# A change to a kernel

A Trainium2 kernel in raw Bass. Each change is traced through the code before it is run; then its result is given, and at the end why.

## The inputs

From the reference program:

~~~python
kernel_name = 'mk_macaron_d1_jaxref_r8_93d57e'
_drawn_inputs = setup_inputs
def setup_inputs(seed: int=0):
    np.random.seed(seed)
    _w = jnp.asarray
    def _L0_attn_setup():
        import jax, jax.numpy as jnp
        import numpy as np
        B, L, IN_DIM = (4, 256, 128)
        H, D = (16, 64)
        OUT_DIM = 128
        key = jax.random.key(seed)
        k1, k2, k3 = jax.random.split(key, 3)
        inputs = jax.random.normal(k1, (B, L, IN_DIM), dtype=jnp.float32)
        W_qkv = jax.random.normal(k2, (IN_DIM, 3 * H * D), dtype=jnp.float32) * IN_DIM ** (-0.5)
        W_out = jax.random.normal(k3, (H * D, OUT_DIM), dtype=jnp.float32) * (H * D) ** (-0.5)
        return {'inputs': inputs, 'W_qkv': W_qkv, 'W_out': W_out}
    _L0_attn_in = _L0_attn_setup()
    def _L0_ffn_setup():
        import jax, jax.numpy as jnp
        import numpy as np
        E, K = (8, 4)
        B, S, D = (4, 128, 128)
        H = D * 2 * 4 // 3
        def _swiglu(u, w1, w2, w3):
            h = jnp.einsum('...d,hd->...h', u, w1)
            v = jnp.einsum('...d,hd->...h', u, w2)
            return jnp.einsum('...h,dh->...d', jax.nn.sigmoid(h) * h * v, w3)
        key = jax.random.key(seed)
        ks = jax.random.split(key, 9)
        std = 0.02
        return {'x': jax.random.normal(ks[0], (B, S, D), jnp.float32), 'Wg': jax.random.normal(ks[1], (E, D), jnp.float32) * std, 'routing_bias': jnp.zeros((E,), jnp.float32), 'W1': jax.random.normal(ks[2], (E, H, D), jnp.float32) * std, 'W2': jax.random.normal(ks[3], (E, H, D), jnp.float32) * std, 'W3': jax.random.normal(ks[4], (E, D, H), jnp.float32) * std, 'Ws1': jax.random.normal(ks[5], (H, D), jnp.float32) * std, 'Ws2': jax.random.normal(ks[6], (H, D), jnp.float32) * std, 'Ws3': jax.random.normal(ks[7], (D, H), jnp.float32) * std}
    _L0_ffn_in = _L0_ffn_setup()
    _d = {'L0_attn_inputs': _L0_attn_in['inputs'], 'L0_attn_W_qkv': _L0_attn_in['W_qkv'], 'L0_attn_W_out': _L0_attn_in['W_out'], 'L0_ffn_Wg': _L0_ffn_in['Wg'], 'L0_ffn_routing_bias': _L0_ffn_in['routing_bias'], 'L0_ffn_W1': _L0_ffn_in['W1'], 'L0_ffn_W2': _L0_ffn_in['W2'], 'L0_ffn_W3': _L0_ffn_in['W3'], 'L0_ffn_Ws1': _L0_ffn_in['Ws1'], 'L0_ffn_Ws2': _L0_ffn_in['Ws2'], 'L0_ffn_Ws3': _L0_ffn_in['Ws3']}
    _x0 = _d['L0_attn_inputs']
    _d['L0_attn_inputs'] = jax.random.normal(jax.random.fold_in(jax.random.key(seed), 1), (4, 512, 128), dtype=_x0.dtype)
    del _x0
    return _d
def setup_inputs(seed=0):
    import zlib
    import numpy as np
    out = dict(_drawn_inputs(seed))
    spreads = {'L0_ffn_routing_bias': (0.0, 0.8)}
    factors = {'L0_ffn_Wg': 8.0,
     'L0_ffn_W1': 8.0,
     'L0_ffn_W2': 8.0,
     'L0_ffn_W3': 8.0,
     'L0_ffn_Ws1': 6.105,
     'L0_ffn_Ws2': 6.013,
     'L0_ffn_Ws3': 6.045}
    for name, (base, spread) in spreads.items():
        noise = np.random.default_rng([zlib.crc32(name.encode()), seed]).standard_normal(out[name].shape)
        drawn = base * np.exp(spread * noise) if base else spread * noise
        out[name] = jnp.asarray(drawn.astype(out[name].dtype))
    for name, factor in factors.items():
        out[name] = (out[name] * factor).astype(out[name].dtype)
    return out
~~~

## The kernel

This version passes the check below. Parts that the changes do not touch are left out, as marked.

~~~python
from contextlib import ExitStack
import concourse.bass as bass
from concourse import mybir
F32 = mybir.dt.float32
F32R = mybir.dt.float32r
F16 = mybir.dt.float16
BF16 = mybir.dt.bfloat16
U32 = mybir.dt.uint32
ALU = mybir.AluOpType
ACT = mybir.ActivationFunctionType
AX = mybir.AxisListType
# ... lines 12 to 17 stand in the diff
class Signal:
    def __init__(self, sem):
        self.sem, self.value = sem, 0
class Queue:
    def __init__(self):
        self.steps, self.passed = [], {}
    def wait(self, *tokens):
        for signal, value in tokens:
            if self.passed.get(signal, 0) < value:
                self.passed[signal] = value
                self.steps.append(lambda eng, s=signal.sem, v=value: eng.wait_ge(s, v))
    def do(self, issue, signal=None, by=1):
        if signal is None:
            self.steps.append(issue)
            return None
        self.steps.append(lambda eng: issue(eng).then_inc(signal.sem, by))
        signal.value += by
        return signal, signal.value
    def play(self, eng):
        for step in self.steps:
            step(eng)
class Buffer:
    def __init__(self, tensor):
        self.t, self.free, self.ready = tensor, [], []
class Ring:
    def __init__(self, buffers):
        self.buffers, self.taken = buffers, 0
    def take(self):
        self.taken += 1
        return self.buffers[(self.taken - 1) % len(self.buffers)]
def macaron(nc, x, w_qkv, w_out, w_gate, routing_bias, w1, w2, w3, ws1, ws2, ws3, out, weight_scratch):
    B, L, D = x.shape
    E, HID, _ = w1.shape
    NE = E + 1
    NT = L // P
    INNER = w_out.shape[0]
    HEAD = 64
    PAIRS = INNER // P
    TILES = [(j * P, min(P, HID - j * P)) for j in range((HID + P - 1) // P)]
    NJ = len(TILES)
    assert D == P and L == 512 and NJ == 3 and 2 * HEAD == P
    with ExitStack() as ctx:
        def sb(name, shape, dt=F32):
            return ctx.enter_context(nc.sbuf_tensor(name, shape, dt))
        def bank(name):
            return Buffer(ctx.enter_context(nc.psum_tensor(name, [P, 512], F32)))
        def signal(name):
            return Signal(ctx.enter_context(nc.semaphore(name)))
        w1h, w1l = sb("w1h", [P, NE, HID], F32R), sb("w1l", [P, NE, HID], F32R)
        w2h, w2l = sb("w2h", [P, NE, HID], F32R), sb("w2l", [P, NE, HID], F32R)
        w3h, w3l = sb("w3h", [P, NE, NJ, D], F32R), sb("w3l", [P, NE, NJ, D], F32R)
        wqkvh, wqkvl = sb("wqkvh", [P, 3 * INNER], F32R), sb("wqkvl", [P, 3 * INNER], F32R)
        woh, wol = sb("woh", [P, PAIRS, D], F32R), sb("wol", [P, PAIRS, D], F32R)
# ... lines 71 to 83 left out
        xs = sb("xs", [P, B * NT, D])
        xs_ready = [[] for _ in range(B)]
        xn = Buffer(sb("xn", [P, NT, D]))
        stats = sb("stats", [P, NT, 6])
# ... lines 88 to 94 stand in the diff
                       .rearrange("p (t i j) -> p t i j", t=NT, i=E) for k in range(2)]
        rank = sb("rank", [P, NT, E])
        shifted = sb("shifted", [P, NT, E])
        expo = sb("expo", [P, NT, E])
        chosen = sb("chosen", [P, NT, E])
        total = sb("total", [P, NT])
        inv_total = sb("inv_total", [P, NT])
# ... lines 102 to 113 stand in the diff
        pTh = Ring([Buffer(sb(f"pTh{i}", [P, 512], F16)) for i in range(3)])
        pTl = Ring([Buffer(sb(f"pTl{i}", [P, 512], F16)) for i in range(3)])
        neg_max = sb("neg_max", [P, 2, NT, 2])
# ... lines 117 to 119 left out
        attn = Buffer(sb("attn", [P, NT, P]))
        aTh, aTl = Buffer(sb("aTh", [P, L], F32R)), Buffer(sb("aTl", [P, L], F32R))
        raw12 = [vh.t[:, :, :].rearrange("p t n -> p (t n)")[:, i * 1536:(i + 1) * 1536].bitcast(F32)
                 .rearrange("p (w j d) -> p w j d", w=2, j=3) for i in range(2)]
        raw3 = [vl.t[:, :, :].rearrange("p t n -> p (t n)")[:, i * 1024:i * 1024 + 2 * HID].bitcast(F32)
# ... lines 125 to 132 stand in the diff
        raw_w_in = [signal(f"raw_w_in{i}") for i in range(2)]
        route_stored = signal("route_stored")
        wide_in = [signal(f"wide_in{i}") for i in range(2)]
        stored = signal("stored")
# ... lines 137 to 142 stand in the diff
        gate_done = signal("gate_done")
        qk_done = signal("qk_done")
        v_done = signal("v_done")
        scores_done = signal("scores_done")
# ... lines 147 to 153 stand in the diff
        dve_glu = signal("dve_glu")
        dve_acc = signal("dve_acc")
        dve_small = signal("dve_small")
        dve_max = signal("dve_max")
        SP, POOL, PE, ACTQ, DVE = Queue(), Queue(), Queue(), Queue(), Queue()
        def f32(ap):
            return ap.bitcast(F32)
        chunk_of = lambda t, b: t[b].rearrange("(t p) d -> p t d", p=P)
        x_tok = [SP.do(lambda e, b=b: e.dma_start(xs[:, b * NT:(b + 1) * NT, :], chunk_of(x, b)), x_in[b], 16)
                 for b in range(1)]
        wg_raw = attn.t[0:E, 0, :]
        SP.do(lambda e: e.dma_start(wg_raw, w_gate), small_in, 16)
        small_tok = SP.do(lambda e: e.dma_start(bias_b[:, :], routing_bias.rearrange("(a n) -> a n", a=1)
                                                .broadcast_to([P, E])), small_in, 16)
        raw_free = [[], []]
        raw_ready = {}
        def load_expert(n):
            i = n % 2
            SP.wait(*raw_free[i])
            srcs = [ws1, ws2] if n == 0 else [w1[n - 1], w2[n - 1]]
            for k, src in enumerate(srcs):
                SP.do(lambda e, k=k, src=src: e.dma_start(
                    raw12[i][:, k, 0:2, :], src[0:2 * P, :].rearrange("(j p) d -> p j d", p=P)), raw_in[i], 16)
                SP.do(lambda e, k=k, src=src: e.dma_start(raw12[i][0:HID - 2 * P, k, 2, :], src[2 * P:HID, :]),
                      raw_in[i], 16)
            raw_ready[n] = SP.do(lambda e: e.dma_start(raw3[i], ws3 if n == 0 else w3[n - 1]), raw_in[i], 16)
        raw_w_free = [[], []]
        wide_weights = [(w_qkv[:, c * 512:(c + 1) * 512], wqkvh[:, c * 512:(c + 1) * 512],
                         wqkvl[:, c * 512:(c + 1) * 512]) for c in range(3 * INNER // 512)]
        wide_weights += [(w_out.rearrange("(k p) d -> p k d", p=P)[:, 4 * c:4 * c + 4, :],
                          woh[:, 4 * c:4 * c + 4, :], wol[:, 4 * c:4 * c + 4, :]) for c in range(PAIRS // 4)]
        attn_weights = []
        def load_attention_weight(c):
            src, high, low = wide_weights[c]
            i = c % 2
            raw = raw_w[i] if c < 3 * INNER // 512 else raw_w[i].rearrange("p (k d) -> p k d", k=4)
            SP.wait(*raw_w_free[i])
            tok = SP.do(lambda e: e.dma_start(raw, src), raw_w_in[i], 16)
            POOL.wait(tok)
            tok = POOL.do(lambda e: e.tensor_copy(high, raw), pool_split)
            POOL.wait(tok)
            tok = POOL.do(lambda e: e.tensor_tensor(low, raw, f32(high), ALU.subtract), pool_split)
            raw_w_free[i] = [tok]
            attn_weights.append(tok)
        POOL.do(lambda e: e.memset(ident[:, :], 0.0), consts_made)
        POOL.do(lambda e: e.memset(causal[:, :], 0.0), consts_made)
        POOL.do(lambda e: e.memset(earlier[:, :, :], 1.0), consts_made)
        tok = POOL.do(lambda e: e.memset(neg_half[:, :], -0.5), consts_made)
        POOL.wait(tok)
        tok = POOL.do(lambda e: e.affine_select(out=ident[:, :], in_=ident[:, :], compare_op=ALU.not_equal, fill=1.0,
                                                base=0, pattern=[[-1, P]], channel_multiplier=1), consts_made)
        POOL.do(lambda e: e.affine_select(out=causal[:, :], in_=causal[:, :], compare_op=ALU.is_ge, fill=MASKED,
                                          base=0, pattern=[[-1, P]], channel_multiplier=1), consts_made)
        POOL.do(lambda e: e.affine_select(out=earlier[:, :, :], in_=earlier[:, :, :], compare_op=ALU.is_gt, fill=0.0,
                                          base=0, pattern=[[1, E], [-1, E]], channel_multiplier=0), consts_made)
        POOL.wait(tok)
        consts = POOL.do(lambda e: e.tensor_copy(ident_b[:, :], ident[:, :]), consts_made)
        bk = banks.take()
        PE.wait(consts, small_tok)
        tok = PE.do(lambda e: e.transpose(bk.t[:, 0:E], wg_raw, ident[0:E, 0:E]), turned)
        attn.free = [tok]
        ACTQ.wait(tok)
        tok = ACTQ.do(lambda e: e.activation(wgh[:, :], bk.t[:, 0:E], ACT.Copy), act_high)
        DVE.wait(tok)
        gate_weights = DVE.do(lambda e: e.tensor_tensor(wgl[:, :], bk.t[:, 0:E], f32(wgh[:, :]), ALU.subtract), dve_low)
        bk.free = [gate_weights]
        def split_bank(src, high, low, after, scale=None):
            ACTQ.wait(*after)
# ... lines 222 to 231 left out
        def prepare_expert(n):
            i = n % 2
            PE.wait(raw_ready[n])
            ready = []
            for k, (high, low) in enumerate(((w1h, w1l), (w2h, w2l))):
                bk = banks.take()
                PE.wait(*bk.free)
# ... lines 239 to 245 left out
            PE.wait(*bk.free)
            for j, (h0, m) in enumerate(TILES):
                tok = PE.do(lambda e, j=j, h0=h0, m=m, bk=bk: e.transpose(
                    bk.t[0:m, j * D:(j + 1) * D], raw3[i][:, h0:h0 + m], ident[:, :]),
                    turned if j == NJ - 1 else None)
            raw_free[i] = [tok]
            m = TILES[-1][1]
            both = split_bank(bk.t[:, 0:2 * D], w3h[:, n, 0:2, :].rearrange("p j d -> p (j d)"),
                              w3l[:, n, 0:2, :].rearrange("p j d -> p (j d)"), [tok])
            DVE.wait(both[0])
            tail = split_bank(bk.t[0:m, 2 * D:3 * D], w3h[0:m, n, 2, :], w3l[0:m, n, 2, :], [tok, both[1]])
            bk.free = tail
            expert_ready[n] = ready + both + tail
        def three_pass(ps, high, low, mhigh, mlow, signal=None, first=True, last=True):
            PE.do(lambda e: e.matmul(ps, high, mhigh, start=first, stop=False))
            PE.do(lambda e: e.matmul(ps, high, mlow, start=False, stop=False))
            return PE.do(lambda e: e.matmul(ps, low, mhigh, start=False, stop=last), signal)
        def layer_norm(b, halves):
            rows = [xs[:, b * NT + t, :] for t in range(NT)]
            DVE.wait(*xs_ready[b])
            for t in range(NT):
                tok = DVE.do(lambda e, t=t: e.bn_stats(stats[:, t, :], rows[t]), dve_small)
            DVE.wait(tok)
            for t in range(NT):
                tok = DVE.do(lambda e, t=t: e.bn_aggr(moments[:, t, :], stats[:, t, :]), dve_small)
            DVE.wait(tok)
            tok = DVE.do(lambda e: e.tensor_scalar(var_eps[:, :], moments[:, :, 1], LN_EPS, None, ALU.add), dve_small)
            POOL.wait(tok, consts)
            tok = POOL.do(lambda e: e.tensor_tensor(rstd[:, :], var_eps[:, :], neg_half[:, :], ALU.pow), pool_small)
            DVE.wait(tok, *xn.free)
            for t in range(NT):
                tok = DVE.do(lambda e, t=t: e.tensor_scalar(xn.t[:, t, :], rows[t], moments[:, t, 0:1],
                                                            rstd[:, t:t + 1], ALU.subtract, ALU.mult), dve_small)
            yield
            bk = banks.take()
            PE.wait(tok, *bk.free)
            for t in range(NT):
                tok = PE.do(lambda e, t=t: e.transpose(bk.t[:, t * P:(t + 1) * P], xn.t[:, t, :], ident[:, :]),
                            turned if t == NT - 1 else None)
            xn.free = [tok]
            xh, xl = halves
            ACTQ.wait(*xh.free)
            DVE.wait(*xl.free)
            bk.free = split_bank(bk.t[:, :], xh.t[:, :], xl.t[:, :], [tok])
            xh.ready = xl.ready = bk.free
        scratch_ready = {}
        def router(c, b, xh, xl):
            bk = banks.take()
            PE.wait(*bk.free, *xh.ready, gate_weights)
            for t in range(NT):
                s = slice(t * P, (t + 1) * P)
                tok = three_pass(bk.t[:, t * E:(t + 1) * E], xh.t[:, s], xl.t[:, s], wgh[:, :], wgl[:, :],
                                 gate_done if t == NT - 1 else None)
            rows_i = lambda a: a[:, :, :].unsqueeze(3).broadcast_to([P, NT, E, E])
            rows_j = lambda a: a[:, :, :].unsqueeze(2).broadcast_to([P, NT, E, E])
            over = lambda a: a[:, :].unsqueeze(2).broadcast_to([P, NT, E])
            def small(issue, *waits):
                DVE.wait(*waits)
                return DVE.do(issue, dve_small)
            tok = small(lambda e: e.tensor_tensor(gate[:, :, :], bk.t[:, 0:NT * E].rearrange("p (t n) -> p t n", t=NT),
                                                  bias_b[:, :].unsqueeze(1).broadcast_to([P, NT, E]), ALU.add),
                        tok, small_tok)
            bk.free = [tok]
            t_top = small(lambda e: e.tensor_reduce(top[:, :], gate[:, :, :], AX.X, ALU.max), tok)
            small(lambda e: e.tensor_tensor(beats, rows_j(gate), rows_i(gate), ALU.is_gt))
            tok = small(lambda e: e.tensor_tensor(ties, rows_j(gate), rows_i(gate), ALU.is_equal))
            t_shift = small(lambda e: e.tensor_tensor(shifted[:, :, :], gate[:, :, :], over(top), ALU.subtract), t_top)
            tok = small(lambda e: e.tensor_tensor(ties, ties,
                                                  earlier[:, :, :].unsqueeze(1).broadcast_to([P, NT, E, E]), ALU.mult),
                        tok, consts)
            ACTQ.wait(t_shift)
            t_exp = ACTQ.do(lambda e: e.activation(expo[:, :, :], shifted[:, :, :], ACT.Exp), act_exp)
            tok = small(lambda e: e.tensor_tensor(beats, beats, ties, ALU.add), tok)
            tok = small(lambda e: e.tensor_reduce(rank[:, :, :], beats, AX.X, ALU.add), tok)
            tok = small(lambda e: e.scalar_tensor_tensor(chosen[:, :, :], rank[:, :, :], float(TOP_K), expo[:, :, :],
# ... lines 321 to 327 stand in the diff
            PE.wait(tok, *bt.free)
            tok = PE.do(lambda e: e.transpose(bt.t[0:NT * E, 0:P], route.t[:, :, :].rearrange("p t n -> p (t n)"),
                                              ident[:, :]), turned)
            route.free = [tok]
# ... lines 332 to 334 left out
            SP.wait(tok)
            tok = SP.do(lambda e: e.dma_start(weight_scratch[c], routeT.t[:, :]), route_stored, 16)
            routeT.free = [tok]
            scratch_ready[c] = tok
        def widen(c, e_n):
            n = wide.taken % 2
            buf = wide.take()
            SP.wait(scratch_ready[c], *buf.free)
            src = weight_scratch[c].rearrange("(t n) p -> n t p", t=NT)[e_n:e_n + 1].broadcast_to([P, NT, P])
            buf.ready = [SP.do(lambda e: e.dma_start(buf.t[:, :, :], src), wide_in[n], 16)]
            return buf
        def feed_forward(c, b, xh, xl, prepare):
            work = [(n, j) for n in range(NE) for j in range(NJ)]
            tiles = {}
            if prepare:
# ... lines 350 to 356 stand in the diff
                b1, b2 = banks.take(), banks.take()
                PE.wait(*b1.free, *xh.ready, *expert_ready[n])
                t1 = three_pass(b1.t[0:m, :], w1h[:, n, h0:h0 + m], w1l[:, n, h0:h0 + m], xh.t[:, :], xl.t[:, :],
                                hidden_done)
# ... lines 361 to 373 stand in the diff
                tl = POOL.do(lambda e: e.tensor_tensor(gl.t[0:m, :], g.t[0:m, :], f32(gh.t[0:m, :]), ALU.subtract),
                             pool_split)
                g.free = [th, tl]
                tiles[i] = (gh, gl, [th, tl])
            def down(i):
                n, j = work[i]
                m = TILES[j][1]
# ... lines 381 to 405 stand in the diff
            for i in range(len(work) + LAG):
                if i < len(work):
                    n, j = work[i]
                    if j == 0 and n + 1 < NE and prepare:
                        prepare_expert(n + 1)
# ... lines 411 to 416 stand in the diff
                    wides[n + 1] = widen(c, n)
# ... lines 418 to 423 stand in the diff
            for t in range(NT):
                tok = PE.do(lambda e, t=t: e.transpose(bk.t[:, t * P:(t + 1) * P], acc.t[:, t * P:(t + 1) * P],
                                                       ident[:, :]), turned if t == NT - 1 else None)
            acc.free = [tok]
            add_to_stream(b, bk, tok)
        def add_to_stream(b, bk, tok):
            rows = xs[:, b * NT:(b + 1) * NT, :].rearrange("p t d -> p (t d)")
            DVE.wait(tok)
            tok = DVE.do(lambda e: e.tensor_tensor(rows, rows, bk.t[:, :], ALU.add), dve_acc)
            bk.free = [tok]
            xs_ready[b] = [tok]
        def value_range():
            DVE.wait(*attn_weights)
            tok = DVE.do(lambda e: e.tensor_reduce(v_max[:, :], f32(wqkvh[:, 2 * INNER:3 * INNER]), AX.X, ALU.max,
                                                   apply_absolute_value=True), dve_small)
            POOL.wait(tok)
            tok = POOL.do(lambda e: e.partition_all_reduce(v_top[:, :], v_max[:, :], P, bass.bass_isa.ReduceOp.max),
                          pool_small)
            DVE.wait(tok)
            tok = DVE.do(lambda e: e.tensor_scalar(v_max[:, :], v_top[:, :], 2.0 ** -100, 2.0 ** 100, ALU.max,
                                                   ALU.min), dve_small)
            DVE.wait(tok)
            tok = DVE.do(lambda e: e.tensor_scalar(v_pow[:, :].bitcast(U32), v_max[:, :].bitcast(U32), 0x7F800000,
                                                   None, ALU.bitwise_and), dve_small)
            DVE.wait(tok)
            tok = DVE.do(lambda e: e.reciprocal(v_inv[:, :], v_pow[:, :]), dve_small)
            DVE.wait(tok)
            DVE.do(lambda e: e.tensor_scalar(v_scale[:, :], v_inv[:, :], 8.0, None, ALU.mult), dve_small)
            return DVE.do(lambda e: e.tensor_scalar(pv_scale[:, :], v_inv[:, :], 8.0, P_SCALE, ALU.mult, ALU.mult),
                          dve_small)
        UNITS = [[(0, 3)], [(0, 2), (0, 0)], [(1, 3)], [(1, 2), (1, 0)], [(0, 1), (1, 1)]]
        SEGS = []
        for unit in UNITS:
            at, segs = 0, []
            for head, qt in unit:
                segs.append((head, qt, at))
                at += (qt + 1) * P
            SEGS.append(segs)
        NU = len(UNITS)
        def attention(b, xh, xl, scale_tok):
            qk_ready, scored, probs_of, turned_of, o_last = {}, {}, {}, {}, {}
            def project_v(t, half):
# ... lines 466 to 468 left out
                bk = banks.take()
                PE.wait(*bk.free, *xh.ready, *attn_weights)
                tok = three_pass(bk.t[:, :], xh.t[:, s], xl.t[:, s], wqkvh[:, wide_cols], wqkvl[:, wide_cols], v_done)
                ACTQ.wait(scale_tok, *vh.free)
                DVE.wait(scale_tok, *vl.free)
                bk.free = split_bank(bk.t[:, :], vh.t[:, t, cols], vl.t[:, t, cols], [tok], v_scale[:, 0:1])
                return bk.free
            def project_qk(p):
                bufs = qk[p % 2]
                ready = []
                for k in range(2):
                    cols = slice(k * INNER + p * P, k * INNER + (p + 1) * P)
                    high, low = bufs[2 * k], bufs[2 * k + 1]
                    bk = banks.take()
                    PE.wait(*bk.free, *xh.ready, *attn_weights)
                    tok = three_pass(bk.t[:, :], wqkvh[:, cols], wqkvl[:, cols], xh.t[:, :], xl.t[:, :], qk_done)
                    ACTQ.wait(*high.free)
# ... lines 486 to 490 left out
            def scores(n):
                p, u = divmod(n, NU)
                qh, ql, kh, kl = qk[p % 2]
                bk = banks.take()
                PE.wait(*bk.free, *qk_ready[p], consts)
                first_head, tok = SEGS[u][0][0], None
                for head, qt, at in SEGS[u]:
                    if head != first_head:
                        PE.wait(tok)
                    rows = slice(head * HEAD, (head + 1) * HEAD)
                    q, keys = slice(qt * P, (qt + 1) * P), slice(0, (qt + 1) * P)
                    three_pass(bk.t[:, at:at + (qt + 1) * P], qh.t[rows, q], ql.t[rows, q],
                               kh.t[rows, keys], kl.t[rows, keys], last=False)
                    tok = PE.do(lambda e, a=at + qt * P: e.matmul(bk.t[:, a:a + P], ident_b[:, :], causal[:, :],
# ... lines 505 to 508 left out
            def maxima(n):
                p, u = divmod(n, NU)
                bk, tok = scored[n]
                DVE.wait(tok)
                for head, qt, at in SEGS[u]:
                    tok = DVE.do(lambda e, h=head, q=qt, at=at: e.tensor_reduce(
                        neg_max[:, p % 2, q, h:h + 1], bk.t[:, at:at + (q + 1) * P], AX.X, ALU.max, negate=True),
                        dve_max)
                scored[n] = (bk, tok)
            def exponentials(n):
                p, u = divmod(n, NU)
                bk, tok = scored.pop(n)
                par = p % 2
                pr = probs.take()
                ACTQ.wait(tok, *pr.free)
                if u == 0:
                    ACTQ.wait(*sums_free[par])
                for head, qt, at in SEGS[u]:
                    tok = ACTQ.do(lambda e, h=head, q=qt, at=at: e.activation(
                        pr.t[:, at:at + (q + 1) * P], bk.t[:, at:at + (q + 1) * P], ACT.Exp,
                        bias=neg_max[:, par, q, h:h + 1], accum_out=row_sum[:, par, q, h:h + 1]), act_exp)
                bk.free = [tok]
                probs_of[n] = (pr, tok)
                exp_of_pair[p] = tok
            def turn(n):
                u = n % NU
                pr, tok = probs_of.pop(n)
                cols = sum((qt + 1) * P for _, qt, _ in SEGS[u])
                bk = banks.take()
                PE.wait(tok, *bk.free)
                for k in range(cols // P):
                    tok = PE.do(lambda e, k=k: e.transpose(bk.t[:, k * P:(k + 1) * P], pr.t[:, k * P:(k + 1) * P],
# ... lines 541 to 543 left out
            def split_turned(n):
                bk, cols, tok = turned_of[n]
                th, tl = pTh.take(), pTl.take()
                ACTQ.wait(*th.free)
                DVE.wait(*tl.free)
                bk.free = split_bank(bk.t[:, 0:cols], th.t[:, 0:cols], tl.t[:, 0:cols], [tok], P_SCALE)
                turned_of[n] = (th, tl, bk.free)
# ... lines 551 to 557 stand in the diff
                for head, qt, at in SEGS[u]:
                    dst = o.t[:, (qt * 2 + head) * HEAD:(qt * 2 + head + 1) * HEAD]
                    dims = slice(p * P + head * HEAD, p * P + (head + 1) * HEAD)
                    for kt in range(qt + 1):
                        blk = slice(at + kt * P, at + (kt + 1) * P)
                        tok = three_pass(dst, th.t[:, blk], tl.t[:, blk], vh.t[:, kt, dims], vl.t[:, kt, dims],
                                         pv_done if kt == qt else None, first=kt == 0, last=kt == qt)
                th.free = tl.free = [tok]
# ... lines 566 to 572 stand in the diff
                sums_free[par] = [tok]
                DVE.wait(tok)
                tok = DVE.do(lambda e: e.reciprocal(inv_sum[:, par], scaled_sum[:, par]), dve_small)
                DVE.wait(tok, o_last[p], *attn.free)
                tok = DVE.do(lambda e: e.tensor_tensor(
                    attn.t[:, :, :].rearrange("p q (h d) -> p (q h) d", h=2),
                    o.t[:, :].rearrange("p (s d) -> p s d", d=HEAD),
                    inv_sum[:, par].rearrange("p q h -> p (q h)").unsqueeze(2).broadcast_to([P, NT * 2, HEAD]),
                    ALU.mult), dve_acc)
                o.free = attn.ready = [tok]
            def turn_heads(p):
                bk = banks.take()
                PE.wait(*attn.ready, *bk.free)
                for t in range(NT):
                    tok = PE.do(lambda e, t=t: e.transpose(bk.t[:, t * P:(t + 1) * P], attn.t[:, t, :], ident[:, :]),
                                turned if t == NT - 1 else None)
                attn.free = [tok]
                ACTQ.wait(*aTh.free)
                DVE.wait(*aTl.free)
                bk.free = split_bank(bk.t[:, :], aTh.t[:, :], aTl.t[:, :], [tok])
                aTh.ready = bk.free
# ... lines 594 to 601 stand in the diff
            v_ready = []
            exp_of_pair = {}
            TURN_LAG, PV_LAG, HEADS_LAG, OUT_LAG, QK_AT = 2, 4, 5, 6, 2
            project_qk(0)
# ... lines 606 to 625 stand in the diff
                        divide((n - PV_LAG) // NU)
                m = n - HEADS_LAG
                if m >= 0 and m % NU == NU - 1 and m < LAST:
                    turn_heads(m // NU)
                m = n - OUT_LAG
                if m >= 0 and m % NU == NU - 1 and m < LAST:
# ... lines 632 to 643 stand in the diff
                tok = PE.do(lambda e, t=t: e.transpose(bk.t[:, t * P:(t + 1) * P], yT[:, t * P:(t + 1) * P],
                                                       ident[:, :]), turned if t == NT - 1 else None)
# ... lines 646 to 699 stand in the diff
        block = ctx.enter_context(nc.Block())
        block.sync(SP.play)
        block.gpsimd(POOL.play)
        block.tensor(PE.play)
        block.scalar(ACTQ.play)
# ... lines 705 to 707 left out
def kernel(**inputs):
    import numpy as np
    import concourse.bacc as bacc
    from concourse.bass_utils import run_bass_kernel_spmd
    nc = bacc.Bacc("TRN2", target_bir_lowering=False, num_devices=1)
    arrays, args = {}, []
    for name in _INS:
        a = np.ascontiguousarray(inputs[name])
        arrays[f"in_{name}"] = a
        args.append(nc.dram_tensor(f"in_{name}", a.shape, mybir.dt.from_np(a.dtype), kind="ExternalInput").ap())
    shape = inputs["L0_attn_inputs"].shape
    out = nc.dram_tensor("out", shape, F32, kind="ExternalOutput").ap()
    experts = inputs["L0_ffn_Wg"].shape[0]
    tiles = shape[1] // P
    scratch = nc.dram_tensor("weight_scratch", (3 * shape[0], tiles * experts, P), F32, kind="Internal").ap()
# ... lines 723 to 725 left out
~~~

## The check

Each version is built for the chip and then run in the instruction-level simulator with its race detector on. The run must end, and the outputs must be finite and agree with the reference within bounds. A version can fail by a data race, a semaphore race, a deadlock, NaN or inf, wrong values, a read of memory that it has not written, or a refusal by the build. The simulator fills memory that was never written with NaN and refuses most reads of bytes that still belong to an earlier tile. The race detector takes semaphore waits and drains, with what follows from them, as order. Queue order serves between TensorE's matmuls and transposes, except in the row-tile case below; on another engine it does not order a compute instruction's write after an earlier compute instruction's read, whatever the distance. It also counts as data races, when nothing orders them, two engines on one PSUM bank and 32-partition quadrant, reads included; two matmuls from different row tiles of one tiling mode into one bank and quadrant; and two Pool instructions in which different Q7 cores both read or both write the same 16 partitions, the cores being counted from each operand's start partition. A wait on an engine's compute instruction covers its earlier compute instructions. Most reads of SBUF or PSUM bytes last written under another tensor's name are refused, padding included.

## Change 1, to the kernel above

~~~diff
--- before.py
+++ after.py
@@ -12,6 +12,8 @@
 P = 128
 LN_EPS = 1e-5
 TOP_K = 4
+GLU_SCALE = 0.5 * 0.5
+FF_SHARE = 0.62
 ENDING = 2
 MASKED = -8e30
 P_SCALE = 4096.0
@@ -88,7 +90,7 @@
         moments = sb("moments", [P, NT, 2])
         var_eps = sb("var_eps", [P, NT])
         rstd = sb("rstd", [P, NT])
-        xnT = Ring([(Buffer(sb(f"xnTh{i}", [P, L], F32R)), Buffer(sb(f"xnTl{i}", [P, L], F32R))) for i in range(2)])
+        xnT = Ring([(Buffer(sb(f"xnTh{i}", [P, L], F32R)), Buffer(sb(f"xnTl{i}", [P, L], F32R))) for i in range(3)])
         gate = sb("gate", [P, NT, E])
         top = sb("top", [P, NT])
         beats, ties = [xn.t[:, :, :].rearrange("p t d -> p (t d)")[:, k * NT * E * E:(k + 1) * NT * E * E]
@@ -102,12 +104,10 @@
         route = Buffer(sb("route", [P, NT, E]))
         routeT = Buffer(sb("routeT", [NT * E, P]))
         wide = Ring([Buffer(sb(f"wide{i}", [P, NT, P])) for i in range(2)])
-        silu = Ring([Buffer(sb(f"silu{i}", [P, L])) for i in range(2)])
-        glu = Ring([Buffer(sb(f"glu{i}", [P, L])) for i in range(2)])
+        glu = Ring([Buffer(sb(f"glu{i}", [P, L])) for i in range(3)])
         gluh = Ring([Buffer(sb(f"gluh{i}", [P, L], F32R)) for i in range(3)])
         glul = Ring([Buffer(sb(f"glul{i}", [P, L], F32R)) for i in range(3)])
         acc = Buffer(sb("acc", [P, L]))
-        part = Buffer(sb("part", [P, L]))
         qk = [[Buffer(sb(f"{n}{i}", [P, L], F32R)) for n in ("qh", "ql", "kh", "kl")] for i in range(2)]
         vh, vl = Buffer(sb("vh", [P, NT, INNER], F16)), Buffer(sb("vl", [P, NT, INNER], F16))
         probs = Ring([Buffer(sb(f"probs{i}", [P, 512])) for i in range(3)])
@@ -125,8 +125,9 @@
                 for i in range(2)]
         raw_w = [probs.buffers[i].t[:, :] for i in range(2)]
         banks = Ring([bank(f"bank{i}") for i in range(5)])
-        sum_bank = bank("sum_bank")
-        o_banks = [bank("o_bank0"), bank("o_bank1")]
+        down_bank = bank("down_bank")
+        y_bank = bank("y_bank")
+        o_bank = bank("o_bank")
         x_in = [signal(f"x_in{b}") for b in range(B)]
         small_in = signal("small_in")
         raw_in = [signal(f"raw_in{i}") for i in range(2)]
@@ -137,6 +138,7 @@
         consts_made = signal("consts_made")
         pool_split = signal("pool_split")
         pool_small = signal("pool_small")
+        pool_acc = signal("pool_acc")
         turned = signal("turned")
         hidden_done = signal("hidden_done")
         down_done = signal("down_done")
@@ -147,7 +149,7 @@
         pv_done = signal("pv_done")
         y_done = signal("y_done")
         act_high = signal("act_high")
-        act_silu = signal("act_silu")
+        act_tanh = signal("act_tanh")
         act_exp = signal("act_exp")
         act_copy = signal("act_copy")
         dve_low = signal("dve_low")
@@ -321,7 +323,7 @@
                                                          ALU.is_lt, ALU.mult), tok, t_exp)
             tok = small(lambda e: e.tensor_reduce(total[:, :], chosen[:, :, :], AX.X, ALU.add), tok)
             tok = small(lambda e: e.reciprocal(inv_total[:, :], total[:, :]), tok)
-            tok = small(lambda e: e.scalar_tensor_tensor(route.t[:, :, :], chosen[:, :, :], 0.5, over(inv_total),
+            tok = small(lambda e: e.scalar_tensor_tensor(route.t[:, :, :], chosen[:, :, :], GLU_SCALE, over(inv_total),
                                                          ALU.mult, ALU.mult), tok, *route.free)
             yield
             bt = banks.take()
@@ -350,7 +352,8 @@
                 load_expert(0)
                 load_expert(1)
                 prepare_expert(0)
-                yield from router(c, b, xh, xl)
+                for _ in router(c, b, xh, xl):
+                    pass
             def hidden(i):
                 n, j = work[i]
                 h0, m = TILES[j]
@@ -361,13 +364,21 @@
                 PE.wait(*b2.free)
                 t2 = three_pass(b2.t[0:m, :], w2h[:, n, h0:h0 + m], w2l[:, n, h0:h0 + m], xh.t[:, :], xl.t[:, :],
                                 hidden_done)
-                s, g, gh, gl = silu.take(), glu.take(), gluh.take(), glul.take()
-                ACTQ.wait(t1, *s.free)
-                ts = ACTQ.do(lambda e: e.activation(s.t[0:m, :], b1.t[0:m, :], ACT.Silu), act_silu)
-                b1.free = [ts]
-                DVE.wait(t2, ts, *g.free)
-                tg = DVE.do(lambda e: e.tensor_tensor(g.t[0:m, :], s.t[0:m, :], b2.t[0:m, :], ALU.mult), dve_glu)
-                b2.free = s.free = [tg]
+                g = glu.take()
+                ACTQ.wait(t1, *g.free)
+                tok = ACTQ.do(lambda e: e.activation(g.t[0:m, :], b1.t[0:m, :], ACT.Tanh, scale=0.5), act_tanh)
+                DVE.wait(tok)
+                tok = DVE.do(lambda e: e.scalar_tensor_tensor(g.t[0:m, :], g.t[0:m, :], 1.0, b1.t[0:m, :], ALU.add,
+                                                              ALU.mult), dve_glu)
+                b1.free = [tok]
+                DVE.wait(t2, tok)
+                tok = DVE.do(lambda e: e.tensor_tensor(g.t[0:m, :], g.t[0:m, :], b2.t[0:m, :], ALU.mult), dve_glu)
+                b2.free = [tok]
+                tiles[i] = (g, tok)
+            def split_hidden(i):
+                m = TILES[work[i][1]][1]
+                g, tg = tiles[i]
+                gh, gl = gluh.take(), glul.take()
                 ACTQ.wait(tg, *gh.free)
                 th = ACTQ.do(lambda e: e.activation(gh.t[0:m, :], g.t[0:m, :], ACT.Copy), act_high)
                 POOL.wait(th, tg, *gl.free)
@@ -381,25 +392,26 @@
                 gh, gl, ready = tiles.pop(i)
                 PE.wait(*ready)
                 if j == 0:
-                    PE.wait(*sum_bank.free)
-                tok = three_pass(sum_bank.t[:, :], w3h[0:m, n, j, :], w3l[0:m, n, j, :], gh.t[0:m, :], gl.t[0:m, :],
+                    PE.wait(*down_bank.free)
+                tok = three_pass(down_bank.t[:, :], w3h[0:m, n, j, :], w3l[0:m, n, j, :], gh.t[0:m, :], gl.t[0:m, :],
                                  down_done, first=j == 0, last=j == NJ - 1)
                 gh.free = gl.free = [tok]
                 if j < NJ - 1:
                     return
                 if n == 0:
                     DVE.wait(tok, *acc.free)
-                    tok = DVE.do(lambda e: e.tensor_scalar(acc.t[:, :], sum_bank.t[:, :], 0.5, None, ALU.mult),
+                    tok = DVE.do(lambda e: e.tensor_scalar(acc.t[:, :], down_bank.t[:, :], GLU_SCALE, None, ALU.mult),
                                  dve_acc)
-                    sum_bank.free = acc.ready = [tok]
+                    down_bank.free = acc.ready = [tok]
                     return
                 w = wides.pop(n)
+                part = glu.take()
                 DVE.wait(tok, *w.ready, *part.free)
-                tok = DVE.do(lambda e: e.tensor_tensor(part.t[:, :], sum_bank.t[:, :],
+                tok = DVE.do(lambda e: e.tensor_tensor(part.t[:, :], down_bank.t[:, :],
                                                        w.t[:, :, :].rearrange("p t n -> p (t n)"), ALU.mult), dve_acc)
-                w.free = sum_bank.free = [tok]
-                DVE.wait(tok, *acc.ready)
-                tok = DVE.do(lambda e: e.tensor_tensor(acc.t[:, :], acc.t[:, :], part.t[:, :], ALU.add), dve_acc)
+                w.free = down_bank.free = [tok]
+                POOL.wait(tok, *acc.ready)
+                tok = POOL.do(lambda e: e.tensor_tensor(acc.t[:, :], acc.t[:, :], part.t[:, :], ALU.add), pool_acc)
                 part.free = acc.ready = [tok]
             wides = {}
             LAG = 2
@@ -411,6 +423,10 @@
                         if n + 2 < NE:
                             load_expert(n + 2)
                     hidden(i)
+                    yield
+                    split_hidden(i)
+                else:
+                    yield
                 if i >= LAG:
                     down(i - LAG)
                 if i < len(work) and j == NJ - 1 and n + 1 < NE:
@@ -418,6 +434,7 @@
                 yield i >= len(work) - 1
                 if i == len(work) - 1:
                     xh.free = xl.free = [(hidden_done, hidden_done.value)]
+            yield
             yield True
             bk = banks.take()
             PE.wait(*acc.ready, *bk.free)
@@ -551,7 +568,7 @@
             def weigh(n):
                 p, u = divmod(n, NU)
                 th, tl, ready = turned_of.pop(n)
-                o = o_banks[p % 2]
+                o = o_bank
                 PE.wait(*ready, *v_ready)
                 if u == 0:
                     PE.wait(*o.free)
@@ -566,7 +583,7 @@
                 o_last[p] = tok
             def divide(p):
                 par = p % 2
-                o = o_banks[par]
+                o = o_bank
                 DVE.wait(exp_of_pair[p])
                 tok = DVE.do(lambda e: e.tensor_scalar(scaled_sum[:, par], row_sum[:, par], pv_scale[:, 0:1], None,
                                                        ALU.mult), dve_small)
@@ -594,8 +611,8 @@
             def project_out(p):
                 PE.wait(*aTh.ready)
                 if p == 0:
-                    PE.wait(*sum_bank.free)
-                tok = three_pass(sum_bank.t[:, :], woh[:, p, :], wol[:, p, :], aTh.t[:, :], aTl.t[:, :], y_done,
+                    PE.wait(*y_bank.free)
+                tok = three_pass(y_bank.t[:, :], woh[:, p, :], wol[:, p, :], aTh.t[:, :], aTl.t[:, :], y_done,
                                  first=p == 0, last=p == PAIRS - 1)
                 aTh.free = aTl.free = [tok]
                 return tok
@@ -606,20 +623,23 @@
             for t in range(NT):
                 for half in range(INNER // 512):
                     v_ready += project_v(t, half)
+                    yield
+                    yield
+                    yield 1.0
             LAST = NU * PAIRS
             for n in range(LAST + OUT_LAG + 1):
                 if n % NU == QK_AT and n // NU + 1 < PAIRS:
                     project_qk(n // NU + 1)
                 if n < LAST:
                     scores(n)
+                    maxima(n)
+                yield
+                if n < LAST:
+                    exponentials(n)
                 if 0 <= n - TURN_LAG < LAST:
                     turn(n - TURN_LAG)
-                if n < LAST:
-                    maxima(n)
-                if 0 <= n - TURN_LAG < LAST:
                     split_turned(n - TURN_LAG)
-                if n < LAST:
-                    exponentials(n)
+                yield
                 if 0 <= n - PV_LAG < LAST:
                     weigh(n - PV_LAG)
                     if (n - PV_LAG) % NU == NU - 1:
@@ -632,12 +652,12 @@
                     tok = project_out(m // NU)
                 if n == LAST - 1:
                     xh.free = xl.free = [(qk_done, qk_done.value), (v_done, v_done.value)]
-                yield n >= LAST - 1
+                yield FF_SHARE if n < LAST else 1.0
             vh.free = vl.free = [(pv_done, pv_done.value)]
             yT = attn.t[:, :, :].rearrange("p t d -> p (t d)")
             ACTQ.wait(tok, *attn.free)
-            tok = ACTQ.do(lambda e: e.activation(yT[:, :], sum_bank.t[:, :], ACT.Copy), act_copy)
-            sum_bank.free = [tok]
+            tok = ACTQ.do(lambda e: e.activation(yT[:, :], y_bank.t[:, :], ACT.Copy), act_copy)
+            y_bank.free = [tok]
             bk = banks.take()
             PE.wait(tok, *bk.free)
             for t in range(NT):
@@ -646,54 +666,84 @@
             attn.free = [tok]
             add_to_stream(b, bk, tok)
         sums_free = [[], []]
-        ORDER = [("ff1", 0), ("ff1", 1), ("att", 0), ("ff1", 2), ("att", 1), ("ff2", 0), ("ff1", 3), ("att", 2),
-                 ("ff2", 1), ("att", 3), ("ff2", 2), ("ff2", 3)]
-        for b in range(B):
-            if b > 0:
-                x_tok.append(SP.do(lambda e, b=b: e.dma_start(xs[:, b * NT:(b + 1) * NT, :], chunk_of(x, b)),
-                                   x_in[b], 16))
-            xs_ready[b] = [x_tok[b]]
-        def prologue(pos):
-            kind, b = ORDER[pos]
-            yield from layer_norm(b, normed[pos])
-            if kind != "att" and pos > 0:
-                yield
-                yield from router(pos, b, *normed[pos])
-        def layer(pos):
-            kind, b = ORDER[pos]
-            if kind == "att":
-                yield from attention(b, *normed[pos], scale_tok[0])
-            else:
-                yield from feed_forward(pos, b, *normed[pos], prepare=pos == 0)
+        FF_LAYERS = [("ff1", b) for b in range(B)] + [("ff2", b) for b in range(B)]
+        finished = set()
+        def prologue(kind, b, c, halves):
+            needs = {"ff1": None, "att": ("ff1", b), "ff2": ("att", b)}[kind]
+            while needs is not None and needs not in finished:
+                yield "blocked"
+            yield from layer_norm(b, halves)
+            if kind != "att":
+                if c > 0:
+                    yield
+                    yield from router(c, b, *halves)
+        def feed_forward_stream():
+            ending = iter(())
+            halves = ff_halves.take()
+            for _ in prologue(*FF_LAYERS[0], 0, halves):
+                pass
+            for c, (kind, b) in enumerate(FF_LAYERS):
+                present = feed_forward(c, b, *halves, prepare=c == 0)
+                halves = ff_halves.take()
+                ahead = prologue(*FF_LAYERS[c + 1], c + 1, halves) if c + 1 < len(FF_LAYERS) else iter(())
+                steps = 0
+                while True:
+                    next(present)
+                    yield
+                    nearly_done = next(present)
+                    steps += 1
+                    for _ in range(2 * ENDING if steps == 1 else 99 if steps == 2 else 0):
+                        next(ending, None)
+                    if steps == 2 and c > 0:
+                        done(*FF_LAYERS[c - 1])
+                    if c == 0 and steps % 3 == 0 and steps // 3 <= len(wide_weights):
+                        load_attention_weight(steps // 3 - 1)
+                        if steps // 3 == len(wide_weights):
+                            scale_tok.append(value_range())
+                            vh.free = vl.free = raw_free[0] + raw_free[1]
+                            for i in range(2):
+                                probs.buffers[i].free = raw_w_free[i]
+                    if steps >= 10 and steps % 3 == 1:
+                        next(ahead, None)
+                    yield
+                    if nearly_done:
+                        break
+                for said in ahead:
+                    if said == "blocked":
+                        yield
+                        yield
+                ending = present
+            for _ in ending:
+                pass
+            done(*FF_LAYERS[-1])
+        def done(kind, b):
+            finished.add((kind, b))
             if kind == "ff2":
                 SP.wait(*xs_ready[b])
                 SP.do(lambda e: e.dma_start(chunk_of(out, b), xs[:, b * NT:(b + 1) * NT, :]), stored, 16)
+        def attention_stream():
+            for b in range(B):
+                for said in prologue("att", b, None, att_halves):
+                    for share in (None, None, 1.0):
+                        yield share
+                yield from attention(b, *att_halves, scale_tok[0])
+                finished.add(("att", b))
         scale_tok = []
-        normed = [xnT.take() for _ in ORDER]
-        for _ in prologue(0):
-            pass
-        ending = iter(())
-        for pos in range(len(ORDER)):
-            present = layer(pos)
-            ahead = prologue(pos + 1) if pos + 1 < len(ORDER) else iter(())
-            for steps, nearly_done in enumerate(present, 1):
-                for _ in range(ENDING if steps == 1 else 99 if steps == 2 else 0):
-                    next(ending, None)
-                if pos == 0 and steps % 3 == 0 and steps // 3 <= len(wide_weights):
-                    load_attention_weight(steps // 3 - 1)
-                    if steps // 3 == len(wide_weights):
-                        scale_tok.append(value_range())
-                        vh.free = vl.free = raw_free[0] + raw_free[1]
-                        for i in range(2):
-                            probs.buffers[i].free = raw_w_free[i]
-                if steps >= 10 and steps % 3 == 1:
-                    next(ahead, None)
-                if nearly_done:
-                    break
-            for _ in ahead:
-                pass
-            ending = present
-        for _ in ending:
+        ff_halves, att_halves = Ring(xnT.buffers[0:2]), xnT.buffers[2]
+        feeds, attends = feed_forward_stream(), attention_stream()
+        while ("ff1", 0) not in finished:
+            next(feeds)
+        owed, share = 0.0, 1.0
+        while share is not None:
+            owed += share
+            beside = feeds if owed >= 1.0 else iter(())
+            owed -= owed >= 1.0
+            next(attends, None)
+            next(beside, None)
+            next(attends, None)
+            next(beside, None)
+            share = next(attends, None)
+        for _ in feeds:
             pass
         last = (stored, stored.value)
         SP.wait(last, (route_stored, route_stored.value))
~~~

### Trace

1. Hunks in diff order.
- Constants: adds `GLU_SCALE` (0.25) and `FF_SHARE`.
- `xnT`: the ring of pairs goes from 2 to 3.
- `silu` (2) and `part` (1) are removed; `glu` goes from 2 to 3.
- PSUM: `sum_bank` and two `o_banks` become `down_bank`, `y_bank`, `o_bank`.
- Semaphores: adds `pool_acc`; `act_silu` becomes `act_tanh`.
- Router: the factor 0.5 becomes `GLU_SCALE`; the prepare branch drains the router without yielding.
- `hidden`: Silu becomes Tanh plus two DVE ops, with the split moved to `split_hidden`.
- `down`: uses `down_bank`; `part` comes from `glu`; the accumulate moves to Pool with `pool_acc`.
- `feed_forward` loop: extra yields.
- `weigh`, `divide`, `project_out`: new bank names.
- Attention loop: reordered, with three yields per trip.
- Driver: the `ORDER` list, the x load loop, `prologue` and `layer` are replaced by two interleaved streams and `done`.

2. Space. `silu` and `part` return 3 x 2048 = 6144 bytes per partition. The third `xnT` pair takes 4096 and the third `glu` 2048, so growth is zero. PSUM has 5 + 3 = 8 banks, as before.

3. GLU arithmetic. silu(h) = 0.5·h·(1 + tanh(h/2)). Now `g` = (tanh(0.5h) + 1)·h·v, which is 2·silu(h)·v. The old factor 0.5 becomes 0.25, both in `route` and in `acc` for n == 0. The values agree.

4. Operands of `hidden`. `scalar_tensor_tensor(g, g, 1.0, b1)` has one PSUM tensor input, and so does the multiply by `b2`. DVE may read one. ACT also reads `b1`, but DVE waits on the Tanh token. `b1.free` is the DVE token, which follows the ACT read. Writing `g` in place over `g` is guarded by `DVE.wait(tok)` and `DVE.wait(t2, tok)`. Sound.

5. `glu` ring with three slots. Trip i takes one for `g`; `down` on j == 2, n > 0 takes one for `part`. `hidden(i)` and `split_hidden(i)` come before `down(i - 2)` in the same trip, so `g.free = [th, tl]` is set before any later take. `part.free` is the Pool token, set inside `down`. No buffer is retaken with an old free list. `g`'s next writer is ACT and waits on that list; `part`'s writer is DVE and waits too.

6. `acc` on Pool. All its operands are in SBUF: `acc` and `part`. `POOL.wait(tok, *acc.ready)` covers the DVE product and the previous sum. The final transpose waits on `acc.ready`. The next layer's n == 0 write waits on `acc.free`, the transpose token, which follows the Pool sum. Closed.

7. Banks `o_bank` and `y_bank`. With one `o_bank`, pair p+1 starts `weigh` with u == 0 and waits on `o.free`. `divide(p)` is queued in the trip where (n-4) % 5 == 4, one trip before the next u == 0, so the list is current. `y_bank` is written by `project_out` and freed by the ACT copy. Splitting it from `down_bank` keeps the two interleaved streams apart.

8. Driver, inputs of the first layer. What fills `xs`, and who waits for it? The kept line is `x_tok = [SP.do(... dma_start(xs[:, b * NT:(b + 1) * NT, :], chunk_of(x, b)), x_in[b], 16) for b in range(1)]`. It loads b = 0 only. The removed loop issued `x_tok.append(...)` for b = 1, 2, 3 and set `xs_ready[b] = [x_tok[b]]` for all four. No added line has `x_tok` or writes `xs_ready` from a DMA. The only other writer of `xs_ready` is `add_to_stream`. The initial value is `xs_ready = [[] for _ in range(B)]`. The hunk offsets stay at +2 from line 147 to line 321, so nothing was inserted near the load.

9. The first trip. `feed_forward_stream` runs `prologue("ff1", 0, 0, halves)`, with `needs` None, then `layer_norm(0)`. Its `DVE.wait(*xs_ready[0])` is a wait on nothing. `bn_stats(stats[:, 0, :], rows[0])` then reads `xs[:, 0, :]`, which the DMA with `x_in[0]` writes. Is there another path to that DMA? DVE earlier waited on `act_high`, which leads to `turned`, to `consts` and to `small_tok` on `small_in`. Those are two later DMAs on SP. The Trainium skill's DMA page says completion is not FIFO per issuing engine, and only the full count shows that the data landed. A `small_in` count is not the count of `x_in[0]`. No wait on `x_in[0]` appears in any printed queue before this read. The write and the read of `xs[:, 0:4, :]` have no wait on `x_in[0]` between them.

10. The other batches. FF layer c = 1 has b = 1. Its prologue starts at step 10 of layer 0 and reads `xs[:, 4:8, :]`, which no instruction has written. That memory holds the simulator's NaN fill, so batches 1 to 3 would come out NaN or the read would be refused. This comes about ten steps after step 9's read and is certain if reached.

11. Interleaving and `xn`. `beats` and `ties` alias `xn.t`. The attention `layer_norm` writes `xn`, then yields before queuing its transposes, and `feeds` may advance meanwhile. A router step or an FF `layer_norm` in that gap would overwrite `xn`, with `xn.free` still the older token. Whether a router step falls into the gap depends on the `owed` phase; it is possible, and later than both earlier findings.

12. `xnT` halves. `ff_halves` alternates buffers 0 and 1, and attention keeps buffer 2. `xh.free` is set in the last work trip of each layer, before the buffer's next user is normalised two layers on. Closed.

13. Termination of the merge. The attention loops yield in threes: `None, None, 1.0` in `project_v` and two bare yields plus a share in the main loop. After the last trip the generator continues to the next b. At exhaustion `next(attends, None)` gives None and the loop ends. FF2 of batch b is released by `finished.add(("att", b))`. No queue cycle shows.

14. Weighing. Three suspected faults stand. The unguarded read of `xs` for batch 0 is met first, at the first DVE instruction of the first layer norm, whatever the DMA's timing. The unwritten batches 1 to 3 come later and the `xn` overlap later still. If the detector counted the `small_in` wait as covering the earlier x DMA, the unwritten read would be the first failure instead. The forecast is a data race between the x load and `bn_stats`.

Verdict before the run: it fails with a data race (chance of passing: 2 in 100).

### Result

The version read memory that it had not written, or went out of bounds.

~~~text
RuntimeError: Attempt to read data for sbuf tensor xs (id: 30) accessed memory that's uninitialized
~~~

## Trying a fix

Steps 8 to 10 found this fault: the message's `xs` is filled only for batch 0, and no wait reads `x_tok`. The repair restores the three loads and all four `xs_ready` tokens. Step 11's `xn` overlap is mended too, by queuing each layer norm and its transposes without a yield.

~~~diff
--- before.py
+++ after.py
@@ -279,5 +279,4 @@
                 tok = DVE.do(lambda e, t=t: e.tensor_scalar(xn.t[:, t, :], rows[t], moments[:, t, 0:1],
                                                             rstd[:, t:t + 1], ALU.subtract, ALU.mult), dve_small)
-            yield
             bk = banks.take()
             PE.wait(tok, *bk.free)
@@ -667,4 +666,9 @@
             add_to_stream(b, bk, tok)
         sums_free = [[], []]
+        for b in range(B):
+            if b > 0:
+                x_tok.append(SP.do(lambda e, b=b: e.dma_start(xs[:, b * NT:(b + 1) * NT, :], chunk_of(x, b)),
+                                   x_in[b], 16))
+            xs_ready[b] = [x_tok[b]]
         FF_LAYERS = [("ff1", b) for b in range(B)] + [("ff2", b) for b in range(B)]
         finished = set()
@@ -673,5 +677,5 @@
             while needs is not None and needs not in finished:
                 yield "blocked"
-            yield from layer_norm(b, halves)
+            layer_norm(b, halves)
             if kind != "att":
                 if c > 0:
~~~

Every batch is now loaded, and its first layer norm waits for its own full DMA count. With no yield between the writes of `xn` and its transposes, neither stream can overwrite `xn` first, and a router's gate matmuls follow earlier transposes on PE. Space is unchanged. Fewer yields move later bank takes; at most four seem to fall between `scores` and `exponentials`, within the five banks. Left-out lines and the stream merge remain the risk, but a pass is likely. Chance of passing: 85 in 100.

The patched version passed the check.

The run confirms that the restored loads and `xs_ready` tokens cure the refused read of `xs`; it was not made on a chip. The `xn` hunks were never tested alone, so their need is argued from the code, not proven. They give up the pause in `layer_norm` that let other steps be queued between the norm and its transposes. Both streams and every other part of the change stay.

## Why change 1 failed

The deciding rule is the checker's: a DVE read of bytes that nothing has written is refused, on any schedule. Before the change the driver loop protected these reads, since it issued the loads of batches 1 to 3 and gave every batch, batch 0 included, its own load's token through `xs_ready[b]` for `DVE.wait(*xs_ready[b])`.

A chip would be harmed: batches 1 to 3 would be computed from whatever SBUF held.

The trace in hindsight. Steps 8 to 10 reached the cause; step 14 ranked it wrongly. It put the batch 0 race first "whatever the DMA's timing". If it has landed, what shows first depends on a race report. Batch 1's read of `xs[:, 4:8, :]` needs no timing at all, since no step writes those bytes before it. That certain fault pointed to a read of memory never written. The message does not say which batch's read was refused.

Step 14 named an unwritten read as the first failure only if the `small_in` wait covered the x load. That condition fits the result.

Step 11's overlap on `xn` follows from the printed yields, and could also run the other way, with the attention norm overwriting a feed-forward one. No run shows it; the patched version rules it out.

To carry over. When a change rewrites a driver loop, list every load and ready-list assignment the old loop made and find each in the new code. Where one is missing, look for a read with no writer at all as well as for a read that merely lacks a wait.
